# A change to a kernel

A Trainium2 kernel in raw Bass. Each change is traced through the code before it is run; then its result is given, and at the end why.

## The inputs

From the reference program:

~~~python
kernel_name = 'mk_adj_resnorm_d2_adj_r2_c1d30c'
~~~

The reference program's inputs, by name, type and shape:

~~~text
x: float32 [64, 128, 256]
adj: float32 [64, 128, 128]
nodemask: float32 [64, 128]
L0_gnn_Wqk: float32 [256, 512]
L0_gnn_Wv: float32 [256, 256]
L1_gnn_Wq_w: float32 [256, 256]
L1_gnn_Wq_b: float32 [256]
L1_gnn_Wk_w: float32 [256, 256]
L1_gnn_Wk_b: float32 [256]
L1_gnn_Wv_w: float32 [256, 256]
L1_gnn_Wv_b: float32 [256]
~~~

## The kernel

This version passes the check below. Lines that stand in the diff are not repeated here, as marked.

~~~python
from contextlib import ExitStack
import concourse.bass as bass
from concourse import mybir
F32 = mybir.dt.float32
F32R = mybir.dt.float32r
ALU = mybir.AluOpType
ACT = mybir.ActivationFunctionType
AX = mybir.AxisListType
GRAPHS, NODES, DIM = 64, 128, 256
HALVES = DIM // 128
PAIRS = GRAPHS // 2
PAIR_X = 2 * DIM
PAIR_N = 2 * NODES
ADJ_COLS = PAIR_N + 2
VAL_COLS = DIM + 2
EPS = 1e-5
ATT_SCALE = 1.0 / 16.0
P0_COLS = 4 * DIM + HALVES * DIM
P1_COLS = HALVES * (3 * DIM + 2)
WARM_UP = 5
LOOP_FROM, LOOP_TO, UNROLL = 4, 28, 4
FIRST, LAST = -2, PAIRS + 2
def exists(pair):
    return not isinstance(pair, int) or 0 <= pair < PAIRS
def build(nc, x_pairs, xt_pairs, adjt_pairs, params0, params1, value_bias, out_pairs):
    ctx = ExitStack()
    with ctx:
        def sb(name, shape, dt=F32):
            return ctx.enter_context(nc.sbuf_tensor(name, shape, dt))
        def sem(name):
            return ctx.enter_context(nc.semaphore(name))
        def sems(name, n):
            return [sem(f"{name}{i}") for i in range(n)]
        p0 = sb("p0", [128, P0_COLS])
        p1 = sb("p1", [128, P1_COLS])
        wqkT = p0[:, 0:4 * DIM].rearrange("p (t a) -> p t a", t=4)
        wv0 = p0[:, 4 * DIM:P0_COLS].rearrange("p (t a) -> p t a", t=HALVES)
        wq1, wk1 = (p1[:, n * HALVES * (DIM + 1):(n + 1) * HALVES * (DIM + 1)].rearrange("p (t a) -> p t a", t=HALVES)
                    for n in range(2))
        wv1T = p1[:, 2 * HALVES * (DIM + 1):P1_COLS].rearrange("p (t a) -> p t a", t=HALVES)
        bq, bk = wq1[:, :, DIM], wk1[:, :, DIM]
# ... lines 42 to 48 stand in the diff
        at_lo = sb("at_lo", [128, HALVES, DIM], F32R)
        wv1_hi = sb("wv1_hi", [128, HALVES, VAL_COLS], F32R)
        wv1_lo = sb("wv1_lo", [128, HALVES, VAL_COLS], F32R)
        z_bias = sb("z_bias", [128, HALVES])
        s_bias = sb("s_bias", [128, 1])
        x_raw = [sb(f"x_raw{i}", [128, PAIR_X]) for i in range(4)]
        adjt = [sb(f"adjt{i}", [128, ADJ_COLS]) for i in range(4)]
# ... lines 56 to 66 stand in the diff
        exp_sum = sb("exp_sum", [2, 1])
        exp_row = sb("exp_row", [2, 128])
        inv_sum = sb("inv_sum", [2, 1])
        inv_diag = sb("inv_diag", [2, 2])
        p_col = sb("p_col", [128, 2])
        x1_sum = [sb(f"x1_sum{i}", [128, PAIR_X]) for i in range(2)]
        x1 = [sb(f"x1_{i}", [128, PAIR_X]) for i in range(2)]
        x1b = [sb(f"x1b{i}", [128, PAIR_X]) for i in range(2)]
        x1t = sb("x1t", [128, HALVES, 2, 128])
        x1t_hi = sb("x1t_hi", [128, HALVES, 2, 128], F32R)
        x1t_lo = sb("x1t_lo", [128, HALVES, 2, 128], F32R)
        z = sb("z", [128, HALVES, PAIR_N])
        val = sb("val", [128, 2, VAL_COLS])
        score_bias = sb("score_bias", [128, 2])
        exp_s = sb("exp_s", [128, PAIR_N])
# ... lines 82 to 104 stand in the diff
        wqk_loaded, wv0_loaded, params1_loaded, bv_loaded = sem("wqk_loaded"), sem("wv0_loaded"), sem("params1_loaded"), sem("bv_loaded")
        x_loaded, adj_loaded, xt_loaded = sems("x_loaded", 4), sems("adj_loaded", 4), sems("xt_loaded", 2)
        out_stored = sems("out_stored", 4)
        ident_zeroed, ident_ready, consts_ready = sem("ident_zeroed"), sem("ident_ready"), sem("consts_ready")
        bq_widened = sem("bq_widened")
        m0_done, at_done, bias_done = sem("m0_done"), sem("at_done"), sem("bias_done")
# ... lines 111 to 133 stand in the diff
            return 4 * (u - r % 4) + 16
        def transfers2(u, r):
            return 8 * (u - r % 2) + 16
        def norms(t):
            return t + 2
        def slots(eng, slot):
            for t in range(FIRST, LOOP_FROM):
                slot(t, t)
            with eng.Fori(LOOP_FROM, LOOP_TO - UNROLL + 1, UNROLL) as base:
                for j in range(UNROLL):
                    slot(base + j, LOOP_FROM + j)
            for t in range(LOOP_TO, LAST + 1):
                slot(t, t)
        block = ctx.enter_context(nc.Block())
        @block.sync
        def _(sp):
            def load_x(u, r):
                sp.dma_start(x_raw[r % 4][:, :], x_pairs[u]).then_inc(x_loaded[r % 4], 16)
            def load_xt(u, r):
                sp.dma_start(xt_raw[r % 2][:, :], xt_pairs[u]).then_inc(xt_loaded[r % 2], 16)
# ... lines 154 to 159 stand in the diff
                if exists(t + 4) and exists(t + 2):
                    if r + 2 == 0:
                        sp.wait_ge(first_xt_lo_done, 1)
# ... lines 163 to 171 stand in the diff
            sp.dma_start(p0[:, 0:4 * DIM], params0[:, 0:4 * DIM]).then_inc(wqk_loaded, 16)
            for u in range(2):
                load_adj(u, u)
                load_xt(u, u)
                load_x(u, u)
                if u == 0:
                    sp.dma_start(p0[:, 4 * DIM:P0_COLS], params0[:, 4 * DIM:P0_COLS]).then_inc(wv0_loaded, 16)
                    sp.dma_start(p1[:, :], params1).then_inc(params1_loaded, 16)
                    sp.dma_start(bv_all[:, :], value_bias.partition_broadcast(128)).then_inc(bv_loaded, 16)
            for u in range(2, 4):
                load_adj(u, u)
                load_x(u, u)
            for q in out_stored:
                sp.sem_inc(q, 16)
            slots(sp, slot)
            for q in out_stored:
                sp.wait_ge(q, 16 + 16 * PAIRS // 4)
        @block.gpsimd
# ... lines 190 to 243 stand in the diff
            nc.gpsimd.memset(val[:, :, DIM + 1:VAL_COLS], 0.0).then_inc(consts_ready, 1)
            pool.wait_ge(ident_zeroed, 1)
            nc.gpsimd.affine_select(out=ident[:, :], in_=ident[:, :], compare_op=ALU.not_equal, fill=1.0, base=0,
# ... lines 247 to 278 stand in the diff
                    act.wait_ge(score_done, t)
                    act.wait_ge(score_bias_done, t)
                    if exists(t - 2):
                        act.wait_ge(edge_done, t - 1)
                    for g in range(2):
                        last = nc.scalar.activation(exp_s[:, graph(g, NODES)], score_ps[:, g, :], ACT.Exp,
                                                    bias=score_bias[:, g:g + 1])
                    last.then_inc(score_exp_done, 1)
# ... lines 287 to 310 stand in the diff
                        act.wait_ge(biases_ready, 1)
                    for m in range(HALVES):
                        last = nc.scalar.activation(z[:, m, :], z_ps[:, m, :], ACT.Identity, bias=z_bias[:, m:m + 1])
                    last.then_inc(z_copied, 1)
                if exists(t + 2):
# ... lines 316 to 335 stand in the diff
            act.wait_ge(wv0_loaded, 16)
            nc.scalar.copy(w0_hi[:, :, DIM:2 * DIM], wv0).then_inc(wv0_hi_done, 1)
            slots(act, slot)
# ... lines 339 to 365 stand in the diff
                        dve.wait_ge(sum_done, t - 1)
                    nc.vector.tensor_tensor(edge[:, :], exp_s[:, :], adjt[(r - 1) % 4][:, 0:PAIR_N], ALU.mult)\
# ... lines 368 to 402 stand in the diff
                    dve.wait_ge(x1b_done, t)
                    dve.wait_ge(out_stored[(r - 1) % 4], transfers4(t - 1, r - 1))
                    dve.wait_ge(den_inv_done, t)
                    for g in range(2):
                        last = nc.vector.scalar_tensor_tensor(
# ... lines 408 to 422 stand in the diff
                    nc.vector.tensor_tensor(at_lo[:, :, :], at_ps[:, :, 0:DIM], at_hi[:, :, :].bitcast(F32), ALU.subtract)\
                        .then_inc(at_lo_done, 1)
                if exists(t + 2):
                    dve.wait_ge(row_exp_done, t + 3)
                    nc.vector.reciprocal(inv_sum[:, :], exp_sum[:, :]).then_inc(inv_sum_done, 1)
                    dve.wait_ge(inv_sum_done, t + 3)
                    nc.vector.tensor_scalar(inv_diag[:, :], ident[0:2, 0:2], inv_sum[:, 0:1], None, ALU.mult)\
                        .then_inc(inv_diag_done, 1)
                if r == -1:
                    dve.wait_ge(bias_done, 1)
# ... lines 433 to 458 stand in the diff
                    out=w0_lo[:, m, 0:DIM], in0=m0_ps[:, m, :], scalar=ATT_SCALE,
                    in1=w0_hi[:, m, 0:DIM].bitcast(F32), op0=ALU.mult, op1=ALU.subtract).then_inc(m0_lo_done, 1)
            dve.wait_ge(wv0_hi_done, 1)
            nc.vector.tensor_tensor(w0_lo[:, :, DIM:2 * DIM], wv0, w0_hi[:, :, DIM:2 * DIM].bitcast(F32), ALU.subtract)\
# ... lines 463 to 469 stand in the diff
        def _(pe):
            def split_product(out, parts):
                for n, (s_hi, s_lo, m_hi, m_lo) in enumerate(parts):
                    nc.tensor.matmul(out, s_hi, m_hi, start=(n == 0), stop=False)
# ... lines 474 to 495 stand in the diff
                    for k in range(HALVES):
                        mm = nc.tensor.matmul(at_ps[:, m, :], wk1[:, k, m * 128:(m + 1) * 128], wq1[:, k, :],
                                              start=(k == 0), stop=(k == HALVES - 1))
                mm.then_inc(at_done, 1)
            def fold_biases():
                for m in range(HALVES):
                    for k in range(HALVES):
                        nc.tensor.matmul(bias_ps[:, m:m + 1], wq1[:, k, m * 128:(m + 1) * 128], bk[:, k:k + 1],
                                         start=(k == 0), stop=(k == HALVES - 1))
                pe.wait_ge(bq_widened, 1)
                for k in range(HALVES):
                    mm = nc.tensor.matmul(bias_ps[:, HALVES:HALVES + 1], bq_wide[:, k, :], bk[:, k:k + 1],
                                          start=(k == 0), stop=(k == HALVES - 1))
                mm.then_inc(bias_done, 1)
            def slot(t, r):
                if exists(t):
                    pe.wait_ge(x1_done, t + 1)
                    if exists(t - 1):
                        pe.wait_ge(z_copied, t)
                    for g in range(2):
                        for k in range(HALVES):
                            c = g * DIM + k * 128
# ... lines 518 to 525 stand in the diff
                    fold_biases()
                if exists(t - 1):
                    pe.wait_ge(edge_done, t)
                    pe.wait_ge(val_copied, t)
                    for g in range(2):
# ... lines 531 to 536 stand in the diff
                        pe.wait_ge(at_lo_done, 1)
                        pe.wait_ge(wv1_lo_done, 1)
                        pe.wait_ge(biases_ready, 1)
                    for m in range(HALVES):
                        c = slice(m * 128, (m + 1) * 128)
                        mm = split_product(z_ps[:, m, :], [(
# ... lines 543 to 581 stand in the diff
            pe.wait_ge(wqk_loaded, 16)
            for m in range(HALVES):
                for k in range(HALVES):
                    mm = nc.tensor.matmul(m0_ps[:, m, :], wqkT[:, k, m * 128:(m + 1) * 128], wqkT[:, 2 + k, :],
                                          start=(k == 0), stop=(k == HALVES - 1))
                mm.then_inc(m0_done, 1)
            slots(pe, slot)
def kernel(**inputs):
    import numpy as np
    import concourse.bacc as bacc
    from concourse.bass_utils import run_bass_kernel_spmd
    a = {name: np.asarray(value) for name, value in inputs.items()}
    def rows(w):
        return w.reshape(-1, 128, w.shape[-1]).transpose(1, 0, 2).reshape(128, -1)
    x = a["x"].reshape(PAIRS, 2, NODES, HALVES, 128)
    adjt = a["adj"].reshape(PAIRS, 2, NODES, NODES).transpose(0, 3, 1, 2).reshape(PAIRS, NODES, PAIR_N)
    mask = a["nodemask"].reshape(PAIRS, 2, NODES).transpose(0, 2, 1)
    arrays = {
        "x_pairs": x.transpose(0, 2, 1, 3, 4).reshape(PAIRS, NODES, PAIR_X),
        "xt_pairs": x.transpose(0, 4, 3, 1, 2).reshape(PAIRS, 128, PAIR_X),
        "adjt_pairs": np.concatenate([adjt, mask], axis=2),
        "params0": np.concatenate([rows(a["L0_gnn_Wqk"].T), rows(a["L0_gnn_Wv"])], axis=1),
        "params1": np.concatenate([rows(np.concatenate([a["L1_gnn_Wq_w"], a["L1_gnn_Wq_b"][:, None]], axis=1)),
                                   rows(np.concatenate([a["L1_gnn_Wk_w"], a["L1_gnn_Wk_b"][:, None]], axis=1)),
                                   rows(a["L1_gnn_Wv_w"].T)], axis=1),
        "value_bias": a["L1_gnn_Wv_b"],
    }
    arrays = {name: np.ascontiguousarray(value) for name, value in arrays.items()}
    nc = bacc.Bacc("TRN2", target_bir_lowering=False, num_devices=1)
    args = [nc.dram_tensor(name, value.shape, F32, kind="ExternalInput").ap() for name, value in arrays.items()]
    out = nc.dram_tensor("out_pairs", (PAIRS, NODES, PAIR_X), F32, kind="ExternalOutput").ap()
    build(nc, *args, out)
    result = run_bass_kernel_spmd(nc, [arrays], core_ids=[0]).results[0]["out_pairs"]
    return result.reshape(PAIRS, NODES, 2, DIM).transpose(0, 2, 1, 3).reshape(GRAPHS, NODES, DIM)
~~~

## The check

Each version is built for the chip and then run in the instruction-level simulator with its race detector on. The run must end, and the outputs must be finite and agree with the reference within bounds. A version can fail by a data race, a semaphore race, a deadlock, NaN or inf, wrong values, a read of memory that it has not written, or a refusal by the build. The simulator fills memory that was never written with NaN and refuses most reads of bytes that still belong to an earlier tile.

## Change 1, to the kernel above

~~~diff
--- before.py
+++ after.py
@@ -42,7 +42,7 @@
         bq_wide = sb("bq_wide", [128, HALVES, 128])
         bv_all = sb("bv_all", [128, DIM])
         ident = sb("ident", [128, 128])
-        minus_half = sb("minus_half", [128, 4])
+        minus_half = sb("minus_half", [128, 2, 2])
         w0_hi = sb("w0_hi", [128, HALVES, 2 * DIM], F32R)
         w0_lo = sb("w0_lo", [128, HALVES, 2 * DIM], F32R)
         at_hi = sb("at_hi", [128, HALVES, DIM], F32R)
@@ -56,11 +56,7 @@
         xt_raw = [sb(f"xt_raw{i}", [128, PAIR_X]) for i in range(2)]
         xt_hi = [sb(f"xt_hi{i}", [128, HALVES, 2, 128], F32R) for i in range(2)]
         xt_lo = [sb(f"xt_lo{i}", [128, HALVES, 2, 128], F32R) for i in range(2)]
-        x_hi = [sb(f"x_hi{i}", [128, PAIR_X], F32R) for i in range(2)]
-        x_lo = [sb(f"x_lo{i}", [128, PAIR_X], F32R) for i in range(2)]
-        adjm = sb("adjm", [128, PAIR_N])
-        adjm_hi = [sb(f"adjm_hi{i}", [128, PAIR_N], F32R) for i in range(2)]
-        adjm_lo = [sb(f"adjm_lo{i}", [128, PAIR_N], F32R) for i in range(2)]
+        adjm = [sb(f"adjm{i}", [128, PAIR_N]) for i in range(2)]
         agg = sb("agg", [128, 2, DIM])
         w_col = sb("w_col", [128, 2])
         neg_max = sb("neg_max", [2, 1])
@@ -82,23 +78,22 @@
         edge = sb("edge", [128, PAIR_N])
         den_inv = sb("den_inv", [128, 2])
         x2 = [sb(f"x2_{i}", [128, PAIR_X]) for i in range(4)]
-        stats1 = sb("stats1", [128, 2, 6])
-        stats2 = sb("stats2", [128, 2, 6])
-        mean_var = sb("mean_var", [128, 4, 2])
-        var_eps = sb("var_eps", [128, 4])
-        rstd = sb("rstd", [128, 4])
-        shift = sb("shift", [128, 4])
+        stats = sb("stats", [128, 2, 2, 3])
+        neg_mean = sb("neg_mean", [128, 2, 2])
+        var_eps = sb("var_eps", [128, 2, 2])
+        rstd = [sb(f"rstd{i}", [128, 2, 2]) for i in range(2)]
+        shift = [sb(f"shift{i}", [128, 2, 2]) for i in range(2)]
         ps = ctx.enter_context(nc.psum_tensor("ps", [128, 8, 512], F32))
         x1t_ps = ps[:, 0, :].rearrange("p (t g n) -> p t g n", t=HALVES, g=2)
         z_ps = ps[:, 0, :].rearrange("p (t n) -> p t n", t=HALVES)
         sum_ps = ps[:, 1:3, :]
         score_ps = ps[:, 1:3, 384:512]
         val_ps = ps[:, 3:5, :]
-        y_ps = ps[:, 5:7, 0:DIM]
-        agg_ps = ps[:, 5:7, DIM:2 * DIM]
+        yv_ps = ps[:, 5:7, :]
+        y_ps, v0_ps = ps[:, 5:7, 0:DIM], ps[:, 5:7, DIM:2 * DIM]
         w_row_ps = ps[0:2, 5, 0:NODES]
         p_col_ps = ps[:, 6, 0:2]
-        v0_ps = ps[:, 7, :].rearrange("p (g d) -> p g d", g=2)
+        agg_ps = ps[:, 7, :].rearrange("p (g d) -> p g d", g=2)
         m0_ps = ps[:, 1:3, 0:DIM]
         at_ps = ps[:, 3:5, 0:DIM + 1]
         bias_ps = ps[:, 1, 256:256 + HALVES + 1]
@@ -111,23 +106,20 @@
         m0_hi_done, m0_lo_done, wv0_hi_done, wv0_lo_done = sem("m0_hi_done"), sem("m0_lo_done"), sem("wv0_hi_done"), sem("wv0_lo_done")
         wv1_hi_done, wv1_lo_done, at_hi_done, at_lo_done = sem("wv1_hi_done"), sem("wv1_lo_done"), sem("at_hi_done"), sem("at_lo_done")
         biases_ready = sem("biases_ready")
-        y_done = sems("y_done", 2)
-        x1t_done, w_row_done, p_col_done, v0_done = sem("x1t_done"), sem("w_row_done"), sem("p_col_done"), sem("v0_done")
+        agg_done, w_row_done, p_col_done, x1t_done = sem("agg_done"), sem("w_row_done"), sem("p_col_done"), sem("x1t_done")
+        yv_done = sems("yv_done", 2)
         sum_done, z_done, val_done, score_done = sem("sum_done"), sem("z_done"), sem("val_done"), sem("score_done")
-        xt_hi_done, x_hi_done, adjm_hi_done = sem("xt_hi_done"), sem("x_hi_done"), sem("adjm_hi_done")
-        agg_copied = sems("agg_copied", 2)
-        x1t_copied, row_exp_done, z_copied = sem("x1t_copied"), sem("row_exp_done"), sem("z_copied")
-        val_copied, score_exp_done, x1_done, out_done = sem("val_copied"), sem("score_exp_done"), sem("x1_done"), sem("out_done")
-        w_done = sems("w_done", 2)
+        xt_hi_done, agg_copied, x1t_copied, z_copied = sem("xt_hi_done"), sem("agg_copied"), sem("x1t_copied"), sem("z_copied")
+        row_exp_done, val_copied, score_exp_done = sem("row_exp_done"), sem("val_copied"), sem("score_exp_done")
+        x1_done, out_done = sem("x1_done"), sem("out_done")
+        x1_sum_done, w_done = sems("x1_sum_done", 2), sems("w_done", 2)
         row_max_done, inv_sum_done, inv_diag_done, p_copied = sem("row_max_done"), sem("inv_sum_done"), sem("inv_diag_done"), sem("p_copied")
-        x1_sum_done, stats1_done, x1t_hi_done, x1t_lo_done = sem("x1_sum_done"), sem("stats1_done"), sem("x1t_hi_done"), sem("x1t_lo_done")
+        stats1_done, x1t_hi_done, x1t_lo_done = sem("stats1_done"), sem("x1t_hi_done"), sem("x1t_lo_done")
         score_bias_done, edge_done, den_inv_done = sem("score_bias_done"), sem("edge_done"), sem("den_inv_done")
-        x2_done, stats2_done = sem("x2_done"), sem("stats2_done")
-        norms_ready = sem("norms_ready")
-        mean_var_done, var_eps_done, shift_done = sem("mean_var_done"), sem("var_eps_done"), sem("shift_done")
-        first_xt_lo_done, first_x_lo_done = sem("first_xt_lo_done"), sem("first_x_lo_done")
-        xt_lo_done, adjm_done, adjm_lo_done = sem("xt_lo_done"), sem("adjm_done"), sem("adjm_lo_done")
-        x1b_done, rstd_done = sem("x1b_done"), sem("rstd_done")
+        x2_done, stats2_done, stats_cleared, var_eps_done = sem("x2_done"), sem("stats2_done"), sem("stats_cleared"), sem("var_eps_done")
+        first_xt_lo_done = sem("first_xt_lo_done")
+        xt_lo_done, adjm_done, x1b_done = sem("xt_lo_done"), sem("adjm_done"), sem("x1b_done")
+        rstd_done, shift_done = sem("rstd_done"), sem("shift_done")
         def graph(g, width=DIM):
             return slice(g * width, (g + 1) * width)
         def transfers4(u, r):
@@ -154,6 +146,10 @@
             def load_adj(u, r):
                 sp.dma_start(adjt[r % 4][:, :], adjt_pairs[u]).then_inc(adj_loaded[r % 4], 16)
             def slot(t, r):
+                if exists(t + 4) and exists(t):
+                    sp.wait_ge(x1_sum_done[0], t + 1)
+                    sp.wait_ge(x1_sum_done[1], t + 1)
+                    load_x(t + 4, r + 4)
                 if exists(t + 3) and exists(t - 1):
                     sp.wait_ge(edge_done, t)
                     load_adj(t + 3, r + 3)
@@ -163,9 +159,6 @@
                     else:
                         sp.wait_ge(xt_lo_done, t + 2)
                     load_xt(t + 4, r + 4)
-                if exists(t + 4) and exists(t):
-                    sp.wait_ge(x1_sum_done, t + 1)
-                    load_x(t + 4, r + 4)
                 if exists(t - 3):
                     sp.wait_ge(out_done, t - 2)
                     sp.dma_start(out_pairs[t - 3], x2[(r - 3) % 4][:, :]).then_inc(out_stored[(r - 3) % 4], 16)
@@ -190,54 +183,50 @@
         def _(pool):
             def mask_adj(u, r):
                 pool.wait_ge(adj_loaded[r % 4], transfers4(u, r))
-                if exists(u - 1):
-                    pool.wait_ge(adjm_lo_done, u)
+                if exists(u - 2):
+                    pool.wait_ge(agg_done, u - 1)
                 a = adjt[r % 4]
                 nc.gpsimd.tensor_tensor(
-                    adjm[:, :].rearrange("p (g n) -> p g n", g=2),
+                    adjm[r % 2][:, :].rearrange("p (g n) -> p g n", g=2),
                     a[:, 0:PAIR_N].rearrange("p (g n) -> p g n", g=2),
                     a[:, PAIR_N:ADJ_COLS].unsqueeze(2).broadcast_to([128, 2, NODES]), ALU.mult)\
                     .then_inc(adjm_done, 1)
-            def split_adjm(u, r):
-                pool.wait_ge(adjm_hi_done, u + 1)
-                nc.gpsimd.tensor_tensor(adjm_lo[r % 2][:, :], adjm[:, :],
-                                        adjm_hi[r % 2][:, :].bitcast(F32), ALU.subtract).then_inc(adjm_lo_done, 1)
             def slot(t, r):
+                if exists(t + 1) or exists(t - 2):
+                    pool.wait_ge(var_eps_done, norms(t))
+                    if exists(t - 1):
+                        pool.wait_ge(x1_done, t)
+                    if exists(t - 4):
+                        pool.wait_ge(out_done, t - 3)
+                    nc.gpsimd.tensor_tensor(rstd[r % 2][:, :, :], var_eps[:, :, :], minus_half[:, :, :], ALU.pow)\
+                        .then_inc(rstd_done, 1)
+                    pool.wait_ge(rstd_done, norms(t))
+                    nc.gpsimd.tensor_tensor(shift[r % 2][:, :, :], neg_mean[:, :, :], rstd[r % 2][:, :, :], ALU.mult)\
+                        .then_inc(shift_done, 1)
                 if exists(t + 3):
                     pool.wait_ge(xt_hi_done, t + 4)
                     nc.gpsimd.tensor_tensor(
                         xt_lo[(r + 3) % 2][:, :, :, :].rearrange("p t g n -> p (t g n)"), xt_raw[(r + 3) % 2][:, :],
                         xt_hi[(r + 3) % 2][:, :, :, :].rearrange("p t g n -> p (t g n)").bitcast(F32), ALU.subtract)\
                         .then_inc(xt_lo_done, 1)
-                if exists(t + 3):
-                    mask_adj(t + 3, r + 3)
-                if exists(t + 1) or exists(t - 2):
-                    pool.wait_ge(var_eps_done, norms(t))
-                    if exists(t):
-                        pool.wait_ge(x1_done, t + 1)
-                    if exists(t - 3):
-                        pool.wait_ge(out_done, t - 2)
-                    nc.gpsimd.tensor_tensor(rstd[:, :], var_eps[:, :], minus_half[:, :], ALU.pow).then_inc(rstd_done, 1)
-                if exists(t + 3) and r + 3 >= 2:
-                    pool.wait_ge(x_hi_done, t + 4)
-                    nc.gpsimd.tensor_tensor(x_lo[(r + 3) % 2][:, :], x_raw[(r + 3) % 4][:, :],
-                                            x_hi[(r + 3) % 2][:, :].bitcast(F32), ALU.subtract)
-                if exists(t + 3):
-                    split_adjm(t + 3, r + 3)
                 if r == -2:
                     pool.wait_ge(wv1_hi_done, 1)
                     nc.gpsimd.tensor_tensor(wv1_lo[:, :, 0:DIM], wv1T, wv1_hi[:, :, 0:DIM].bitcast(F32), ALU.subtract)\
                         .then_inc(wv1_lo_done, 1)
-                if exists(t):
-                    pool.wait_ge(x1_done, t + 1)
-                    if isinstance(t, int) and t == 0:
+                if exists(t + 1):
+                    pool.wait_ge(x1_done, t + 2)
+                    if r + 1 == 0:
                         pool.wait_ge(bv_loaded, 16)
+                    if exists(t - 1):
+                        pool.wait_ge(x2_done, t)
                     nc.gpsimd.tensor_tensor(
-                        x1b[r % 2][:, :].rearrange("p (g d) -> p g d", g=2),
-                        x1[r % 2][:, :].rearrange("p (g d) -> p g d", g=2),
+                        x1b[(r + 1) % 2][:, :].rearrange("p (g d) -> p g d", g=2),
+                        x1[(r + 1) % 2][:, :].rearrange("p (g d) -> p g d", g=2),
                         bv_all[:, :].unsqueeze(1).broadcast_to([128, 2, DIM]), ALU.add).then_inc(x1b_done, 1)
+                if exists(t + 3):
+                    mask_adj(t + 3, r + 3)
             nc.gpsimd.memset(ident[:, :], 0.0).then_inc(ident_zeroed, 1)
-            nc.gpsimd.memset(minus_half[:, :], -0.5)
+            nc.gpsimd.memset(minus_half[:, :, :], -0.5)
             nc.gpsimd.memset(wv1_hi[:, :, DIM:VAL_COLS].bitcast(F32), 0.0)
             nc.gpsimd.memset(wv1_lo[:, :, DIM:VAL_COLS].bitcast(F32), 0.0)
             nc.gpsimd.memset(val[:, :, DIM:DIM + 1], 1.0)
@@ -247,32 +236,20 @@
                                     pattern=[[-1, 128]], channel_multiplier=1).then_inc(ident_ready, 1)
             pool.wait_ge(consts_ready, 1)
             mask_adj(0, 0)
-            split_adjm(0, 0)
             slots(pool, slot)
         @block.scalar
         def _(act):
-            def copy_agg(u, g):
-                act.wait_ge(y_done[g], u + 1)
-                if exists(u - 1):
-                    act.wait_ge(w_done[g], u)
-                nc.scalar.copy(agg[:, g, :], agg_ps[:, g, :]).then_inc(agg_copied[g], 1)
             def split_xt(u, r):
                 act.wait_ge(xt_loaded[r % 2], transfers2(u, r))
                 if exists(u - 2):
-                    act.wait_ge(v0_done, u - 1)
+                    act.wait_ge(yv_done[1], u - 1)
                 nc.scalar.copy(xt_hi[r % 2][:, :, :, :].rearrange("p t g n -> p (t g n)"),
                                xt_raw[r % 2][:, :]).then_inc(xt_hi_done, 1)
-            def split_x(u, r):
-                act.wait_ge(x_loaded[r % 4], transfers4(u, r))
-                nc.scalar.copy(x_hi[r % 2][:, :], x_raw[r % 4][:, :]).then_inc(x_hi_done, 1)
-            def split_adjm(u, r):
-                act.wait_ge(adjm_done, u + 1)
-                nc.scalar.copy(adjm_hi[r % 2][:, :], adjm[:, :]).then_inc(adjm_hi_done, 1)
-            def norm(out, in_, first, done):
+            def norm(out, in_, layer, r, done):
                 for g in range(2):
-                    n = first + g
                     last = nc.scalar.activation(out[:, graph(g)], in_[:, graph(g)], ACT.Identity,
-                                                bias=shift[:, n:n + 1], scale=rstd[:, n:n + 1])
+                                                bias=shift[r % 2][:, layer, g:g + 1],
+                                                scale=rstd[r % 2][:, layer, g:g + 1])
                 last.then_inc(done, 1)
             def slot(t, r):
                 if exists(t - 1):
@@ -287,24 +264,28 @@
                 if exists(t):
                     act.wait_ge(x1t_done, t + 1)
                     nc.scalar.copy(x1t[:, :, :, :], x1t_ps).then_inc(x1t_copied, 1)
+                if exists(t + 2):
+                    act.wait_ge(agg_done, t + 3)
+                    if exists(t + 1):
+                        act.wait_ge(w_done[1], t + 2)
+                    nc.scalar.copy(agg[:, :, :], agg_ps).then_inc(agg_copied, 1)
                 if exists(t + 3):
                     split_xt(t + 3, r + 3)
-                if exists(t + 2):
-                    copy_agg(t + 2, 0)
-                if exists(t + 3):
-                    split_x(t + 3, r + 3)
-                if exists(t + 2):
-                    copy_agg(t + 2, 1)
                 if r == -2:
                     act.wait_ge(consts_ready, 1)
                     act.wait_ge(at_done, 1)
                     nc.scalar.copy(wv1_hi[:, :, DIM], at_ps[:, :, DIM])
                     nc.scalar.copy(at_hi[:, :, :], at_ps[:, :, 0:DIM]).then_inc(at_hi_done, 1)
+                    act.wait_ge(params1_loaded, 16)
+                    nc.scalar.copy(wv1_hi[:, :, 0:DIM], wv1T).then_inc(wv1_hi_done, 1)
                 if exists(t - 3):
                     act.wait_ge(shift_done, norms(t) - 1)
-                    norm(x2[(r - 3) % 4], x2[(r - 3) % 4], 2, out_done)
-                if exists(t + 3):
-                    split_adjm(t + 3, r + 3)
+                    norm(x2[(r - 3) % 4], x2[(r - 3) % 4], 1, r - 1, out_done)
+                if exists(t + 1):
+                    act.wait_ge(shift_done, norms(t))
+                    if exists(t - 1):
+                        act.wait_ge(x1b_done, t)
+                    norm(x1[(r + 1) % 2], x1_sum[(r + 1) % 2], 0, r, x1_done)
                 if exists(t):
                     act.wait_ge(z_done, t + 1)
                     if r == 0:
@@ -316,20 +297,10 @@
                     act.wait_ge(row_max_done, t + 3)
                     nc.scalar.activation(exp_row[:, :], w_row_ps, ACT.Exp, bias=neg_max[:, 0:1],
                                          accum_out=exp_sum[:, 0:1]).then_inc(row_exp_done, 1)
-                if r == -2:
-                    act.wait_ge(params1_loaded, 16)
-                    nc.scalar.copy(wv1_hi[:, :, 0:DIM], wv1T).then_inc(wv1_hi_done, 1)
-                if exists(t + 1):
-                    act.wait_ge(shift_done, norms(t))
-                    if exists(t - 1):
-                        act.wait_ge(x1b_done, t)
-                    norm(x1[(r + 1) % 2], x1_sum[(r + 1) % 2], 0, x1_done)
                 if exists(t):
                     act.wait_ge(val_done, t + 1)
                     nc.scalar.copy(val[:, :, 0:DIM], val_ps[:, :, 0:DIM]).then_inc(val_copied, 1)
-            split_adjm(0, 0)
             split_xt(0, 0)
-            split_x(0, 0)
             for m in range(HALVES):
                 act.wait_ge(m0_done, m + 1)
                 nc.scalar.activation(w0_hi[:, m, 0:DIM], m0_ps[:, m, :], ACT.Copy, scale=ATT_SCALE).then_inc(m0_hi_done, 1)
@@ -339,27 +310,27 @@
         @block.vector
         def _(dve):
             def weight(u, r, g):
-                dve.wait_ge(agg_copied[g], u + 1)
+                dve.wait_ge(agg_copied, u + 1)
+                dve.wait_ge(yv_done[g], u + 1)
                 if exists(u - 1):
                     dve.wait_ge(w_row_done, u)
                 nc.vector.tensor_tensor_reduce(agg[:, g, :], y_ps[:, g, :], agg[:, g, :],
                                                adjt[r % 4][:, PAIR_N + g:PAIR_N + g + 1], 0.0, ALU.mult, ALU.add,
                                                w_col[:, g:g + 1]).then_inc(w_done[g], 1)
-            def split_x(u, r):
-                dve.wait_ge(x_hi_done, u + 1)
-                nc.vector.tensor_tensor(x_lo[r % 2][:, :], x_raw[r % 4][:, :], x_hi[r % 2][:, :].bitcast(F32),
-                                        ALU.subtract).then_inc(first_x_lo_done, 1)
+            def both_stats(layer, source):
+                return nc.vector.bn_stats(stats[:, layer, :, :].rearrange("p g s -> p (g s)"),
+                                          source[:, :].rearrange("p (g d) -> p d g", g=2))
             def slot(t, r):
                 if exists(t + 1):
-                    dve.wait_ge(v0_done, t + 2)
+                    dve.wait_ge(p_col_done, t + 2)
+                    nc.vector.tensor_copy(p_col[:, :], p_col_ps).then_inc(p_copied, 1)
                     if exists(t - 1):
                         dve.wait_ge(x1_done, t)
                     dve.wait_ge(p_copied, t + 2)
                     for g in range(2):
-                        last = nc.vector.scalar_tensor_tensor(
+                        nc.vector.scalar_tensor_tensor(
                             out=x1_sum[(r + 1) % 2][:, graph(g)], in0=v0_ps[:, g, :], scalar=p_col[:, g:g + 1],
-                            in1=x_raw[(r + 1) % 4][:, graph(g)], op0=ALU.mult, op1=ALU.add)
-                    last.then_inc(x1_sum_done, 1)
+                            in1=x_raw[(r + 1) % 4][:, graph(g)], op0=ALU.mult, op1=ALU.add).then_inc(x1_sum_done[g], 1)
                 if exists(t - 1):
                     dve.wait_ge(score_exp_done, t)
                     if exists(t - 2):
@@ -368,35 +339,28 @@
                         .then_inc(edge_done, 1)
                 if exists(t):
                     dve.wait_ge(x1t_copied, t + 1)
+                    if exists(t - 1):
+                        dve.wait_ge(val_done, t)
                     nc.vector.tensor_copy(x1t_hi[:, :, :, :], x1t[:, :, :, :]).then_inc(x1t_hi_done, 1)
-                if exists(t):
                     dve.wait_ge(x1t_hi_done, t + 1)
                     nc.vector.tensor_tensor(x1t_lo[:, :, :, :], x1t[:, :, :, :], x1t_hi[:, :, :, :].bitcast(F32),
                                             ALU.subtract).then_inc(x1t_lo_done, 1)
                 if exists(t + 1):
-                    dve.wait_ge(x1_sum_done, t + 2)
-                    for g in range(2):
-                        last = nc.vector.bn_stats(stats1[:, g, :], x1_sum[(r + 1) % 2][:, graph(g)])
-                    last.then_inc(stats1_done, 1)
+                    for g in range(2):
+                        dve.wait_ge(x1_sum_done[g], t + 2)
+                    both_stats(0, x1_sum[(r + 1) % 2]).then_inc(stats1_done, 1)
                 if exists(t + 1) or exists(t - 2):
-                    dve.wait_ge(norms_ready, 1)
-                    if exists(t):
-                        dve.wait_ge(shift_done, norms(t) - 1)
                     if exists(t + 1):
                         dve.wait_ge(stats1_done, t + 2)
                     if exists(t - 2):
                         dve.wait_ge(stats2_done, t - 1)
-                    for g in range(2):
-                        if exists(t + 1):
-                            last = nc.vector.bn_aggr(mean_var[:, g, :], stats1[:, g, :])
-                        if exists(t - 2):
-                            last = nc.vector.bn_aggr(mean_var[:, 2 + g, :], stats2[:, g, :])
-                    last.then_inc(mean_var_done, 1)
-                    dve.wait_ge(mean_var_done, norms(t))
-                    nc.vector.tensor_scalar(var_eps[:, :], mean_var[:, :, 1], EPS, None, ALU.add).then_inc(var_eps_done, 1)
-                if exists(t + 2):
-                    for g in range(2):
-                        weight(t + 2, r + 2, g)
+                    if exists(t):
+                        dve.wait_ge(shift_done, norms(t) - 1)
+                    nc.vector.tensor_scalar(neg_mean[:, :, :], stats[:, :, :, 1], -1.0, None, ALU.mult)
+                    nc.vector.tensor_scalar(var_eps[:, :, :], stats[:, :, :, 2], 1.0 / DIM, EPS, ALU.mult, ALU.add)\
+                        .then_inc(var_eps_done, 1)
+                if exists(t + 2):
+                    weight(t + 2, r + 2, 0)
                 if exists(t - 1):
                     dve.wait_ge(sum_done, t)
                     nc.vector.reciprocal(den_inv[:, :], sum_ps[:, :, DIM]).then_inc(den_inv_done, 1)
@@ -408,15 +372,14 @@
                             out=x2[(r - 1) % 4][:, graph(g)], in0=sum_ps[:, g, 0:DIM], scalar=den_inv[:, g:g + 1],
                             in1=x1b[(r - 1) % 2][:, graph(g)], op0=ALU.mult, op1=ALU.add)
                     last.then_inc(x2_done, 1)
-                if exists(t + 1) or exists(t - 2):
-                    dve.wait_ge(rstd_done, norms(t))
-                    nc.vector.scalar_tensor_tensor(out=shift[:, :], in0=mean_var[:, :, 0], scalar=-1.0, in1=rstd[:, :],
-                                                   op0=ALU.mult, op1=ALU.mult).then_inc(shift_done, 1)
+                if exists(t + 2):
+                    weight(t + 2, r + 2, 1)
+                if exists(t - 1):
+                    dve.wait_ge(x2_done, t)
+                    both_stats(1, x2[(r - 1) % 4]).then_inc(stats2_done, 1)
                 if exists(t + 2):
                     dve.wait_ge(w_row_done, t + 3)
                     nc.vector.tensor_reduce(neg_max[:, :], w_row_ps, AX.X, ALU.max, negate=True).then_inc(row_max_done, 1)
-                if r == -2:
-                    split_x(1, 1)
                 if r == -1:
                     dve.wait_ge(at_hi_done, 1)
                     nc.vector.tensor_tensor(wv1_lo[:, :, DIM], at_ps[:, :, DIM], wv1_hi[:, :, DIM].bitcast(F32), ALU.subtract)
@@ -433,26 +396,15 @@
                     nc.vector.tensor_copy(z_bias[:, :], bias_ps[:, 0:HALVES])
                     nc.vector.tensor_copy(s_bias[:, :], bias_ps[:, HALVES:HALVES + 1]).then_inc(biases_ready, 1)
                     dve.wait_ge(biases_ready, 1)
-                if exists(t - 1):
-                    dve.wait_ge(x2_done, t)
-                    for g in range(2):
-                        last = nc.vector.bn_stats(stats2[:, g, :], x2[(r - 1) % 4][:, graph(g)])
-                    last.then_inc(stats2_done, 1)
-                if exists(t + 2):
-                    dve.wait_ge(p_col_done, t + 3)
-                    if exists(t + 1):
-                        dve.wait_ge(x1_sum_done, t + 2)
-                    nc.vector.tensor_copy(p_col[:, :], p_col_ps).then_inc(p_copied, 1)
                 if exists(t):
                     dve.wait_ge(val_copied, t + 1)
                     nc.vector.tensor_scalar(score_bias[:, :], val_ps[:, :, DIM], s_bias[:, 0:1], None, ALU.add)\
                         .then_inc(score_bias_done, 1)
-            nc.vector.memset(mean_var[:, :, :], 1.0).then_inc(norms_ready, 1)
+            nc.vector.memset(stats[:, :, :, :], 1.0).then_inc(stats_cleared, 1)
             dve.wait_ge(xt_hi_done, 1)
             nc.vector.tensor_tensor(xt_lo[0][:, :, :, :].rearrange("p t g n -> p (t g n)"), xt_raw[0][:, :],
                                     xt_hi[0][:, :, :, :].rearrange("p t g n -> p (t g n)").bitcast(F32), ALU.subtract)\
                 .then_inc(first_xt_lo_done, 1)
-            split_x(0, 0)
             for m in range(HALVES):
                 dve.wait_ge(m0_hi_done, m + 1)
                 nc.vector.scalar_tensor_tensor(
@@ -463,7 +415,7 @@
                 .then_inc(wv0_lo_done, 1)
             dve.wait_ge(params1_loaded, 16)
             nc.vector.tensor_copy(bq_wide[:, :, :], bq.unsqueeze(2).broadcast_to([128, HALVES, 128])).then_inc(bq_widened, 1)
-            dve.wait_ge(norms_ready, 1)
+            dve.wait_ge(stats_cleared, 1)
             dve.wait_ge(ident_ready, 1)
             slots(dve, slot)
         @block.tensor
@@ -474,22 +426,27 @@
                     nc.tensor.matmul(out, s_hi, m_lo, start=False, stop=False)
                     mm = nc.tensor.matmul(out, s_lo, m_hi, start=False, stop=(n == len(parts) - 1))
                 return mm
-            def layer0(u, r, g):
-                pe.wait_ge(adjm_lo_done, u + 1)
+            def aggregate(u, r):
+                pe.wait_ge(adjm_done, u + 1)
+                pe.wait_ge(x_loaded[r % 4], transfers4(u, r))
                 if exists(u - 1):
-                    pe.wait_ge(w_done[g], u)
-                    pe.wait_ge(p_copied, u)
-                if r < 2:
+                    pe.wait_ge(agg_copied, u)
+                for g in range(2):
+                    mm = nc.tensor.matmul(agg_ps[:, g, :], adjm[r % 2][:, graph(g, NODES)], x_raw[r % 4][:, graph(g)],
+                                          start=True, stop=True)
+                mm.then_inc(agg_done, 1)
+            def project(u, r, g):
+                if r == 0:
                     pe.wait_ge(first_xt_lo_done, 1)
-                    pe.wait_ge(first_x_lo_done, u + 1)
-                n = graph(g, NODES)
-                split_product(agg_ps[:, g, :], [(adjm_hi[r % 2][:, n], adjm_lo[r % 2][:, n],
-                                                 x_hi[r % 2][:, graph(g)], x_lo[r % 2][:, graph(g)])])
-                if r == 0:
                     pe.wait_ge(m0_lo_done, HALVES)
-                split_product(y_ps[:, g, :], [(xt_hi[r % 2][:, k, g, :], xt_lo[r % 2][:, k, g, :],
-                                               w0_hi[:, k, 0:DIM], w0_lo[:, k, 0:DIM]) for k in range(HALVES)])\
-                    .then_inc(y_done[g], 1)
+                    pe.wait_ge(wv0_lo_done, 1)
+                elif g == 0:
+                    pe.wait_ge(xt_lo_done, u)
+                if exists(u - 1):
+                    pe.wait_ge(x1_sum_done[g], u)
+                split_product(yv_ps[:, g, :], [(xt_hi[r % 2][:, k, g, :], xt_lo[r % 2][:, k, g, :],
+                                                w0_hi[:, k, :], w0_lo[:, k, :]) for k in range(HALVES)])\
+                    .then_inc(yv_done[g], 1)
             def fold_scores():
                 pe.wait_ge(params1_loaded, 16)
                 for m in range(HALVES):
@@ -518,8 +475,8 @@
                             mm = nc.tensor.transpose(x1t_ps[:, k, g, :], x1[r % 2][:, c:c + 128], ident[:, :])
                     mm.then_inc(x1t_done, 1)
                 if exists(t + 2):
-                    for g in range(2):
-                        layer0(t + 2, r + 2, g)
+                    aggregate(t + 2, r + 2)
+                    project(t + 2, r + 2, 0)
                 if r == -2:
                     fold_scores()
                 if r == -1:
@@ -531,6 +488,8 @@
                         mm = nc.tensor.matmul(sum_ps[:, g, 0:VAL_COLS], edge[:, graph(g, NODES)], val[:, g, :],
                                               start=True, stop=True)
                     mm.then_inc(sum_done, 1)
+                if exists(t + 2):
+                    project(t + 2, r + 2, 1)
                 if exists(t):
                     pe.wait_ge(x1t_lo_done, t + 1)
                     if r == 0:
@@ -543,39 +502,28 @@
                             at_hi[:, k, c], at_lo[:, k, c], x1t_hi[:, k, :, :].rearrange("p g n -> p (g n)"),
                             x1t_lo[:, k, :, :].rearrange("p g n -> p (g n)")) for k in range(HALVES)])
                     mm.then_inc(z_done, 1)
+                if exists(t + 2):
+                    for g in range(2):
+                        pe.wait_ge(w_done[g], t + 3)
+                    nc.tensor.transpose(w_row_ps, w_col[:, :], ident[:, :]).then_inc(w_row_done, 1)
+                if exists(t):
                     for g in range(2):
                         mm = split_product(val_ps[:, g, 0:VAL_COLS], [(
                             x1t_hi[:, k, g, :], x1t_lo[:, k, g, :], wv1_hi[:, k, :], wv1_lo[:, k, :])
                             for k in range(HALVES)])
                     mm.then_inc(val_done, 1)
-                if exists(t + 2):
-                    for g in range(2):
-                        pe.wait_ge(w_done[g], t + 3)
-                    nc.tensor.transpose(w_row_ps, w_col[:, :], ident[:, :]).then_inc(w_row_done, 1)
-                    if r + 2 == 0:
-                        pe.wait_ge(wv0_lo_done, 1)
-                    if exists(t + 1):
-                        pe.wait_ge(x1_sum_done, t + 2)
-                    for g in range(2):
-                        mm = split_product(v0_ps[:, g, :], [(
-                            xt_hi[r % 2][:, k, g, :], xt_lo[r % 2][:, k, g, :],
-                            w0_hi[:, k, DIM:2 * DIM], w0_lo[:, k, DIM:2 * DIM]) for k in range(HALVES)])
-                    mm.then_inc(v0_done, 1)
-                for g in range(2):
-                    if exists(t):
-                        if g == 0:
-                            pe.wait_ge(z_copied, t + 1)
-                            if exists(t - 1):
-                                pe.wait_ge(x2_done, t)
+                    pe.wait_ge(z_copied, t + 1)
+                    if exists(t - 1):
+                        pe.wait_ge(x2_done, t)
+                    for g in range(2):
                         for k in range(HALVES):
                             mm = nc.tensor.matmul(score_ps[:, g, :], z[:, k, graph(g, NODES)], x1t[:, k, g, :],
                                                   start=(k == 0), stop=(k == HALVES - 1))
-                        if g == 1:
-                            mm.then_inc(score_done, 1)
-                    if g == 0 and exists(t + 2):
-                        pe.wait_ge(inv_diag_done, t + 3)
-                        nc.tensor.matmul(p_col_ps, exp_row[:, :], inv_diag[:, :], start=True, stop=True)\
-                            .then_inc(p_col_done, 1)
+                    mm.then_inc(score_done, 1)
+                if exists(t + 2):
+                    pe.wait_ge(inv_diag_done, t + 3)
+                    nc.tensor.matmul(p_col_ps, exp_row[:, :], inv_diag[:, :], start=True, stop=True)\
+                        .then_inc(p_col_done, 1)
             pe.wait_ge(ident_ready, 1)
             for _ in range(WARM_UP):
                 nc.tensor.matmul(ps[:, 0, 0:128], ident[:, :], ident[:, :], start=True, stop=True)
~~~

### Trace

1. The diff, hunk by hunk.
- `minus_half` becomes [128,2,2]. The `x_hi/x_lo` and `adjm_hi/lo` splits go, and `adjm` becomes two buffers.
- `stats` [128,2,2,3], `neg_mean` and `var_eps` are single; `rstd` and `shift` are doubled.
- PSUM: `yv_ps` takes banks 5-6, `v0_ps` their upper halves, `agg_ps` bank 7.
- Semaphores: `agg_done`, `yv_done[2]`, `x1_sum_done[2]` and `stats_cleared` are new; `mean_var_done` and others go.
- SP: `load_x` moves first and waits on both sums.
- Pool: `mask_adj` is doubled, `shift` moves here, x1b moves one slot earlier.
- ACT: one agg copy, no x or adjm splits, norms reordered.
- DVE: one interleaved `bn_stats`, no `bn_aggr`, the p_col copy moves to the slot's start, `weight` is divided.
- PE: `aggregate` in plain fp32, joint `project`, `w_row` and `score` reordered.

2. Does `stats` mean what its readers assume? `"p (g d) -> p d g"` interleaves the graphs, so even elements are graph 0 and odd elements graph 1, 256 each. The six outputs then form [g][count, mean, count*var]. `stats[...,1]` times -1 is the negated mean; `stats[...,2]` times 1/256 plus EPS is the variance term. The old use of six numbers plus `bn_aggr` agrees with this layout. The input is 512 elements. The Trainium skill does not give a limit or pattern rule for this instruction, so a small doubt remains. The memset to 1.0, awaited through `stats_cleared`, fills layer 1 before the first x2 exists.

3. Banks 5 and 6. `project(u,0)` writes bank 5 after `x1_sum_done[0] >= u`. `w_row_ps` overwrites y columns 0:128 only after both `w_done >= u+1`. DVE's max reads bank 5, ACT's Exp waits `row_max_done`, and DVE waits `row_exp_done` before its next bank 5 access. `v0_ps[0]` sits at columns 256:512 and survives. `p_col_ps` in bank 6 is written after `inv_diag_done`, hence after both weights. `project(u+1,1)` waits `x1_sum_done[1] >= u+1`, which follows the p_col copy. The PSUM page's bank × quadrant collision rule is respected here.

4. Bank 7. `aggregate(u)` waits `agg_copied >= u`; ACT waits `agg_done >= u+1`. Two `start=True` products share the bank, but each is a single matmul, so clearing bits loses no partial sum. `adjm[r%2]` for u is rewritten after `agg_done >= u-1`, that is pair u-2 consumed. Both operands are plain F32 in SBUF.

5. Is `agg` in SBUF overwritten early? ACT waits only `w_done[1] >= u`. DVE issues weight 0 before weight 1, and the skill describes VectorE as a strict FIFO, so the later count covers the earlier read.

6. `rstd[r%2]` and `shift[r%2]`: slot t rewrites the buffers of slot t-2. Their readers are x1 of pair t-1 (count t) and out of pair t-4 (count t-3). Pool waits `x1_done >= t` and `out_done >= t-3`. At t=10 that is 10 and 7. At t=33 pair 32 does not exist and `out_done >= 30` covers pair 29. The ACT index `r - 1` for out matches the preceding slot.

7. Can the new order block? At slot -2 PE does aggregate(0), project(0,0), `fold_scores`, project(0,1); the DVE prologue supplies `m0_lo_done` = 2 and `wv0_lo_done` without needing a slot. ACT's `at_done` comes from `fold_scores`, and Pool's wv1 wait follows it. At middle slot t=10, DVE needs `p_col_done >= 12` from PE slot 9; Pool needs var_eps from DVE; ACT's x1 norm needs `shift_done >= 12`; Pool's x1b needs that norm and `x2_done >= 10`. PE's project(12,0) needs `xt_lo_done >= 12` (Pool slot 9) and `x1_sum_done[0] >= 12` (DVE slot 10). No cycle shows.

8. Single-buffered `neg_mean` and `var_eps`: DVE writes, Pool reads. The guard is
`if exists(t): dve.wait_ge(shift_done, norms(t) - 1)`.
At t=-1 this is the first write. At t=0 it waits 1, at t=10 it waits 11, at t=31 it waits 32. At t=32, `exists(32)` is false, yet `exists(t - 2)` is true (30), so DVE writes both buffers with no shift wait. Previously `shift` was a DVE instruction behind `rstd_done`; now the reader is Pool.

9. Does another chain order Pool's slot 31 reads (rstd, then shift, count 33) before DVE's slot 32 writes? After its own slot 31 write, DVE waits for `sum_done >= 31`, `x1b_done >= 31` (Pool slot 29), `out_stored` of pair 26, `val_copied >= 32`, then in slot 32 `score_exp_done >= 32`. ACT's slot 32 Exp precedes its norm, and its last shift wait before that is slot 31's `norms(31) - 1` = 32, i.e. Pool slot 30. PE's pair 31 score rests on `z_copied >= 32` and `x2_done >= 31`, both no later than those points. Pool slot 31 signals only `rstd_done` and `shift_done`, as pair 32 has no x1b and pair 34 no mask or xt_lo. So nothing carries count 33 to DVE's writes.

10. Slot 33 repeats it: `exists(33)` is false, `exists(31)` true. DVE waits only its own `stats2_done >= 32`, while Pool's slot 32 may still read `neg_mean` after its `rstd_done` wait. DVE's slot 32 waits (`sum_done >= 32`, `x1b_done >= 32`, the store of pair 27) do not include `shift_done >= 34`.

11. Remaining places. `x1t_hi/lo` are rewritten after `val_done >= t`. `x1b[(r+1)%2]` is rewritten after `x2_done >= t`, covering pair t-1. `load_x` follows both sums, which come after aggregate through the softmax chain. These hold.

12. The forecast rests on the tail slots 32 and 33: DVE overwrites `neg_mean` and `var_eps` with Pool's previous reads unordered. The missing edge is independent of timing, so a race detector should report it even if the values come out right. The interleaved `bn_stats` operand is the only lesser doubt.

Verdict before the run: it fails with a data race (chance of passing: 10 in 100).

### Result

The version failed with a data race.

~~~text
RaceCondition: Single-core race (core 0)
WRITE(neg_mean) without proper synchronization with prior op READ(neg_mean) which is Pool instruction #174, but this WRITE is only synchronized with Pool instructions through #171.
Prior Instruction I-444 :  PL TensorTensor wait:S[rstd_done]>=33 out=[dt.float32@shift1_set:[[4, 128], [1, 4]]] in=[dt.float32@neg_mean_set:[[4, 128], [1, 4]], dt.float32@rstd1_set:[[4, 128], [1, 4]]] op=AluOpType.mult  update:S[shift_done]++1
Current Instruction I-1425 : DVE TensorScalarPtr wait:S[stats2_done]>=31 out=[dt.float32@neg_mean_set:[[4, 128], [1, 4]]] in=[dt.float32@stats_set+1:[[12, 128], [3, 4]], -1] op0=AluOpType.mult reverse0=False op1=AluOpType.bypass reverse1=False apply_transpose=False is_tensor_scalar_addr=False is_scalar_tensor_tensor=False is_tensor_tensor_scan=False negate_second_output=False 
~~~

## Trying a fix

Steps 8 and 9 found this: Pool's prior READ, `rstd_done`>=33, is slot 31; DVE's WRITE, `stats2_done`>=31, is slot 32, synchronized only through #171, not #174. The `shift_done` guard must cover slots 32 and, by step 10, 33, protecting `neg_mean` and `var_eps` together.

~~~diff
--- before.py
+++ after.py
@@ -355,5 +355,5 @@
                     if exists(t - 2):
                         dve.wait_ge(stats2_done, t - 1)
-                    if exists(t):
+                    if exists(t) or exists(t - 2):
                         dve.wait_ge(shift_done, norms(t) - 1)
                     nc.vector.tensor_scalar(neg_mean[:, :, :], stats[:, :, :, 1], -1.0, None, ALU.mult)
~~~

The guard now runs at every write after slot -1: slot 32 waits for 33 and slot 33 for 34, which Pool reaches in slots 31 and 32. Those Pool slots need only earlier DVE results and ACT norms of earlier slots, so no cycle appears. Slot -1 still skips the wait. The remaining risk is a second tail race or a value error that this race hid; the printed waits show neither. Chance of passing: 90 in 100.

The patched version passed the check.

The run confirms that slots 32 and 33 complete without a race or a deadlock and that the values agree; the patched version was not run on a chip. The patch cures the fault, keeps the whole change and adds only needed order. It gives up DVE's freedom to overwrite both buffers in those two slots before Pool has finished `shift`. The printed code shows no other place to mend.

## Why change 1 failed

The rule that decides the case is that a write to a reused buffer must be ordered after the last read of the old value, also across engines. The Trainium skill's architecture overview agrees: engines run independently, and unsynchronised access to the same memory is a real hazard. In the earlier kernel DVE itself read `mean_var` for `shift`, and its `rstd_done` wait covered Pool's read of `var_eps`. A late Pool could normalise pair 29 with pair 30's mean, so a chip is exposed; not run.

The trace in hindsight. The forecast was right. Steps 8 and 9 decided it: the skipped guard at t = 32, then a search of the other chains that found none carrying count 33. Step 10's second instance in slot 33 follows from the code, and the same repaired line orders it. Step 2's doubt about the interleaved `bn_stats` is settled for the build and simulator, since the patched version keeps that operand and passes; a chip was not run.

To carry over. When the last reader of a single buffer moves to another engine, check the writer's reuse wait in the drain slots, where the guard's `exists` condition may be narrower than the one that lets the write run.
